# A change to a kernel

A Trainium2 kernel in Tile for eight cores. Each change is traced through the code before it is run; then its result is given, and at the end why.

## The inputs

From the reference program:

~~~python
kernel_name = 'mk_adj_preln_d2_adj_128_8f1b4a'
~~~

The reference program's inputs, by name, type and shape, before any split over the cores:

~~~text
x: bfloat16 [16, 1024, 128]
adj: bfloat16 [1024, 1024]
L0_gnn_weight: bfloat16 [128, 128]
L0_gnn_bias: bfloat16 [128]
L1_gnn_w3_w: bfloat16 [128, 256]
L1_gnn_w3_b: bfloat16 [128]
L1_gnn_u3_w: bfloat16 [128, 128]
L1_gnn_u3_b: bfloat16 [128]
L1_gnn_w4_w: bfloat16 [128, 256]
L1_gnn_w4_b: bfloat16 [128]
L1_gnn_w5_w: bfloat16 [128, 256]
L1_gnn_w5_b: bfloat16 [128]
L1_gnn_u5_w: bfloat16 [128, 128]
L1_gnn_u5_b: bfloat16 [128]
~~~

## The kernel

This version passes the check below.

~~~python
from contextlib import ExitStack
from concourse import bass, mybir
from concourse.libnrt import ArmIdentity
from concourse.masks import make_identity
from concourse.kernels.custom_comms.operand import get_peer_info
BF = mybir.dt.bfloat16
F16 = mybir.dt.float16
F32 = mybir.dt.float32
ENG = mybir.EngineType
ACT = mybir.ActivationFunctionType
ALU = mybir.AluOpType
EPS = 1e-5
N, D, NB, NT, NH = 1024, 128, 2, 8, 2
HN = N // NH
CH = 256
STEPS = 5
CORES = 8
ARMS = 128
def input_shard_spec():
    return {"x": (("core_a", "core_b", "hbm"), None, None)}
def kernel(tc, ins, outs):
    nc = tc.nc
    x, adj, out = ins["x"][:, :, :], ins["adj"][:, :], outs[0][:, :, :]
    pe, dve, act, pool, sp = nc.tensor, nc.vector, nc.scalar, nc.gpsimd, nc.sync
    with ExitStack() as es:
        cst = es.enter_context(tc.tile_pool(name="cst", bufs=1))
        wk = es.enter_context(tc.tile_pool(name="wk", bufs=3))
        ps = es.enter_context(tc.tile_pool(name="ps", bufs=1, space=bass.MemoryType.PSUM))
        ident = cst.tile([128, 128], BF, name="ident")
        identh = cst.tile([128, 128], F16, name="identh")
        make_identity(nc, identh[:])
        make_identity(nc, ident[:])
        eps = cst.tile([128, 1], F32, name="eps")
        nhalf = cst.tile([128, 2], F32, name="nhalf")
        warm = cst.tile([128, 1], F32, name="warm")
        dve.memset(eps[:], EPS)
        dve.memset(nhalf[:], -0.5)
        act.activation(out=warm[:], in_=eps[:], func=ACT.Sqrt)
        xs = [cst.tile([128, NT, D], BF, name=f"xs{b}") for b in range(NB)]
        adjT = [cst.tile([128, NT, HN], BF, name=f"adjT{hf}") for hf in range(NH)]
        x_v = x.rearrange("b (t p) d -> b p t d", p=128)
        w0 = cst.tile([128, D], BF, name="w0")
        w3 = cst.tile([128, 2 * D], BF, name="w3")
        w4 = cst.tile([128, 2 * D], BF, name="w4")
        w5 = cst.tile([128, 2 * D], BF, name="w5")
        u3 = cst.tile([128, D], BF, name="u3")
        u5 = cst.tile([128, D], BF, name="u5")
        b0 = cst.tile([128, D], BF, name="b0")
        bias = cst.tile([128, 5], BF, name="bias")
        sp.dma_start(out=xs[0][:, 0:4], in_=x_v[0, :, 0:4])
        sp.dma_start(out=xs[0][:, 4:8], in_=x_v[0, :, 4:8])
        sp.dma_start(out=xs[1][:], in_=x_v[1])
        sp.dma_start(out=b0[:], in_=ins["L0_gnn_bias"][:].rearrange("(a d) -> a d", a=1).broadcast_to([128, D]))
        sp.dma_start(out=w0[:], in_=ins["L0_gnn_weight"][:, :])
        for i in range(N // CH):
            sp.dma_start_transpose(out=adjT[i // 2][:, :, (i % 2) * CH:(i % 2 + 1) * CH], in_=adj[i * CH:(i + 1) * CH, :])
        for t, n in ((w4, "L1_gnn_w4_w"), (w5, "L1_gnn_w5_w"), (w3, "L1_gnn_w3_w"),
                     (u3, "L1_gnn_u3_w"), (u5, "L1_gnn_u5_w")):
            sp.dma_start(out=t[:], in_=ins[n][:, :])
        for i, n in enumerate(("w3_b", "w4_b", "w5_b", "u3_b", "u5_b")):
            sp.dma_start(out=bias[:, i:i + 1], in_=ins["L1_gnn_" + n][:].rearrange("(d a) -> d a", a=1))
        h0 = [cst.tile([128, NT, D], F16, name=f"h0{b}") for b in range(NB)]
        xb = cst.tile([128, NB, NT, D], F32, name="xb")
        x1 = cst.tile([128, NB, NT, D], F32, name="x1")
        hN = [[[cst.tile([128, 4, D], F16, name=f"hN{i}{b}{hf}") for hf in range(NH)] for b in range(NB)] for i in range(2)]
        hT = [[cst.tile([128, HN], F16, name=f"hT{b}{hf}") for hf in range(NH)] for b in range(NB)]
        class LN:
            def __init__(self, n, src, dst):
                self.n, self.src, self.dst = n, src, dst
                self.st = wk.tile([128, n, 6], F32, name=f"st{n}")
                self.mv = wk.tile([128, n, 2], F32, name=f"mv{n}")
                self.sd = wk.tile([128, n], F32, name=f"sd{n}")
                self.rs = wk.tile([128, n], F32, name=f"rs{n}")
                self.nm = wk.tile([128, n], F32, name=f"nm{n}")
            def bn(self, it):
                for i in it:
                    dve.bn_stats(out=self.st[:, i, :], in_=self.src(i))
            def aggr(self, it):
                for i in it:
                    dve.bn_aggr(out=self.mv[:, i, :], in_=self.st[:, i, :])
            def stats(self, it):
                self.bn(it)
                self.aggr(it)
            def sqrt(self):
                act.activation(out=self.sd[:], in_=self.mv[:, :, 1], func=ACT.Sqrt, bias=eps[:])
            def rstd_pool(self):
                pool.tensor_scalar_add(self.sd[:], self.mv[:, :, 1], EPS)
                pool.tensor_tensor(out=self.rs[:], in0=self.sd[:], in1=nhalf[:, :self.n], op=ALU.pow)
            def nmean(self):
                dve.scalar_tensor_tensor(out=self.nm[:], in0=self.mv[:, :, 0], scalar=-1.0, in1=self.rs[:],
                                         op0=ALU.mult, op1=ALU.mult)
            def rstd(self):
                dve.reciprocal(self.rs[:], self.sd[:])
            def coef(self):
                self.rstd()
                self.nmean()
            def norm_act(self, it):
                for i in it:
                    act.activation(out=self.dst(i), in_=self.src(i), func=ACT.Relu, bias=self.nm[:, i:i + 1],
                                   scale=self.rs[:, i:i + 1])
            def norm_ts(self, eng, it):
                for i in it:
                    if eng is pool:
                        pool.tensor_scalar(self.dst(i), self.src(i), self.rs[:, i:i + 1], self.nm[:, i:i + 1], op0=ALU.mult, op1=ALU.add)
                    else:
                        dve.tensor_scalar(self.dst(i), self.src(i), self.mv[:, i, 0:1], self.rs[:, i:i + 1], op0=ALU.subtract, op1=ALU.mult)
        mg, mt, ln2 = {}, {}, {}
        def mm(b, i, ks=range(NT), order=range(NT)):
            if (b, i) not in mg:
                mg[b, i] = ps.tile([128, 2, CH], F32, name=f"mg{b}{i}", tag=(("M0", "M1", "G0", "G1"), ("C0", "C1", "T0", "T1"))[b][i])
            for k in ks:
                pe.matmul(mg[b, i][:, 0], lhsT=h0[b][:, k], rhs=adjT[i // 2][:, k, (i % 2) * CH:(i % 2 + 1) * CH],
                          start=(k == order[0]), stop=(k == order[-1]))
        def mcopy(b, i):
            mt[b, i] = wk.tile([128, CH], BF, name="mT0")
            act.copy(mt[b, i][:], mg[b, i][:, 0])
        def w0_mm(b, i):
            for j in range(2):
                js = slice(j * 128, (j + 1) * 128)
                pe.matmul(mg[b, i][:, 1, js], lhsT=mt[b, i][:, js], rhs=w0[:], start=True, stop=True)
        def relu(b, i):
            h = hN[0][b][i // 2][:, 2 * (i % 2):2 * (i % 2) + 2]
            dve.tensor_scalar_max(h, h, 0.0)
        def x1_add(b, i):
            dve.tensor_add(x1[:, b, 2 * i:2 * i + 2], mg[b, i][:, 1].rearrange("p (t d) -> p t d", d=D), xb[:, b, 2 * i:2 * i + 2])
            ln2[b, i] = LN(2, lambda j: x1[:, b, 2 * i + j], lambda j: hN[0][b][i // 2][:, 2 * (i % 2) + j])
            ln2[b, i].stats(range(2))
        def xb_add(b, hf):
            pool.tensor_add(xb[:, b, hf * 4:hf * 4 + 4], xs[b][:, hf * 4:hf * 4 + 4],
                            b0[:].rearrange("p (a d) -> p a d", a=1).broadcast_to([128, 4, D]))
        w3s = cst.tile([128, D], F32, name="w3s")
        w4s = cst.tile([128, D], F32, name="w4s")
        wb = cst.tile([128, 3, D], F16, name="wb")
        bzp = cst.tile([128, 3], F32, name="bzp")
        bz = cst.tile([128, 3], F32, name="bz")
        wh = cst.tile([128, 3, 128], F16, name="wh")
        ub = cst.tile([128, 2, 128], BF, name="ub")
        def weights_pool():
            pool.tensor_add(w4s[:], w4[:, 0:D], w4[:, D:2 * D])
            pool.tensor_copy(wb[:, 0], w4s[:])
            pool.tensor_add(wb[:, 2], w5[:, 0:D], w5[:, D:2 * D])
            pool.tensor_add(w3s[:], w3[:, 0:D], w3[:, D:2 * D])
            pool.tensor_sub(wb[:, 1], w3s[:], w4s[:])
            pool.tensor_add(bzp[:, 1:2], bias[:, 1:2], bias[:, 3:4])
            pool.tensor_add(bzp[:, 0:1], bias[:, 0:1], bias[:, 3:4])
            pool.tensor_add(bzp[:, 2:3], bias[:, 2:3], bias[:, 4:5])
        def u_t():
            pb = ps.tile([128, 2, 128], BF, name="wpb", tag="M0")
            for j, u in enumerate((u3, u5)):
                pe.transpose(pb[:, j], u[:], ident[:])
            act.copy(ub[:], pb[:])
        ph = {}
        def w_t_mm():
            ph[0] = ps.tile([128, 3, 128], F16, name="wph", tag="G0")
            for j in range(3):
                pe.transpose(ph[0][:, j], wb[:, j], identh[:])
        def w_t_copy():
            act.copy(wh[:], ph[0][:])
        def h_t(b, hf):
            sp.dma_start_transpose(out=hT[b][hf][:].rearrange("p (a b) -> p a b", b=128),
                                   in_=hN[0][b][hf][:].rearrange("p a b -> p (a b)"))
        wT = {"w4": wh[:, 0], "wd": wh[:, 1], "w5": wh[:, 2], "u3": ub[:, 0], "u5": ub[:, 1]}
        class Unit:
            def __init__(self, s, b, hf):
                self.s, self.b, self.hf, self.h, self.done = s, b, hf, hT[b][hf][:], set()
                tags = "MGM" if s == 0 and b == 0 else "CGC" if s == 0 else "MGC"
                self.tag = {n: f"{g}{hf}" for n, g in zip("MGC", tags)}
            def psum(self, n):
                return ps.tile([128, HN], F32, name=n, tag=self.tag[n])[:]
            def prod(self, ts):
                hn = hN[self.s % 2][self.b]
                for t in ts:
                    if t == 0:
                        self.M = self.psum("M")
                    pe.matmul(self.M, lhsT=hn[t // 4][:, t % 4, :], rhs=adjT[self.hf][:, t, :], start=(t == 0), stop=(t == NT - 1))
            def copy(self):
                self.mT = wk.tile([128, HN], BF, name="mT")
                if self.s == 0:
                    act.copy(self.mT[:], self.M)
                else:
                    dve.tensor_copy(self.mT[:], self.M)
            def gate(self):
                self.G = self.psum("G")
                pe.matmul(self.G, lhsT=wT["u3"], rhs=self.h, start=True, stop=False)
                pe.matmul(self.G, lhsT=wT["w4"], rhs=self.mT[:], start=False, stop=True)
            def reset(self):
                self.r = wk.tile([128, HN], F16, name="r")
                act.activation(out=self.r[:], in_=self.G, func=ACT.Sigmoid, bias=bz[:, 1:2])
            def rest(self):
                s, b, hf, h = self.s, self.b, self.hf, self.h
                rh, z, hv, df = (wk.tile([128, HN], F16, name=n) for n in ("rh", "z", "hv", "df"))
                dve.tensor_mul(rh[:], self.r[:], h)
                pe.matmul(self.G, lhsT=wT["wd"], rhs=self.mT[:], start=False, stop=True, skip_group_check=True)
                act.activation(out=z[:], in_=self.G, func=ACT.Sigmoid, bias=bz[:, 0:1])
                C = self.psum("C")
                pe.matmul(C, lhsT=wT["w5"], rhs=self.mT[:], start=True, stop=False)
                pe.matmul(C, lhsT=wT["u5"], rhs=rh[:], start=False, stop=True)
                act.activation(out=hv[:], in_=C, func=ACT.Tanh, bias=bz[:, 2:3])
                dve.tensor_sub(df[:], hv[:], h)
                dve.tensor_mul(df[:], df[:], z[:])
                dve.tensor_add(h, df[:], h)
                hnext = hN[(s + 1) % 2][b][hf][:]
                if s < STEPS - 2 or b == 0:
                    sp.dma_start_transpose(out=hnext, in_=h)
                else:
                    T = ps.tile([128, HN], F16, name="T", tag=f"T{hf}")
                    for j in range(4):
                        pe.transpose(T[:, j * 128:(j + 1) * 128], h[:, j * 128:(j + 1) * 128], identh[:])
                    dve.tensor_copy(hnext, T[:].rearrange("p (t d) -> p t d", d=D))
            def finish(self):
                for n, f in (("prod", lambda: self.prod(range(NT))), ("copy", self.copy), ("gate", self.gate),
                             ("reset", self.reset), ("rest", self.rest)):
                    if n not in self.done:
                        f()
        first = [Unit(0, 0, hf) for hf in range(NH)]
        first[0].done = {"prod"}
        first[1].done = {"prod", "copy", "gate", "reset"}
        with tc.manual_schedule(engines={ENG.PE, ENG.DVE, ENG.Activation, ENG.Pool}):
            wp = ps.tile([128, 128], F32, name="wp", tag="T1")
            for j in range(17):
                pe.matmul(wp[:], lhsT=ident[:], rhs=xs[1][:, 0], start=True, stop=True)
            A, B = 0, 1
            R4 = range(4)
            la = [LN(4, lambda i, o=o: xs[0][:, o + i], lambda i, o=o: h0[0][:, o + i]) for o in (0, 4)]
            lb = [LN(4, lambda i, o=o: xs[1][:, o + i], lambda i, o=o: h0[1][:, o + i]) for o in (0, 4)]
            la[0].stats(R4)
            la[0].sqrt()
            la[1].bn(R4)
            la[0].coef()
            la[1].aggr(R4)
            la[0].norm_act((0, ))
            la[0].norm_ts(pool, (2, 3))
            la[1].sqrt()
            la[0].norm_act((1, ))
            lb[0].bn((0, ))
            la[1].coef()
            la[1].norm_act((3, ))
            la[1].norm_ts(pool, (2, ))
            la[1].norm_ts(dve, (0, 1))
            dve.tensor_scalar_max(h0[0][:, 2:7], h0[0][:, 2:7], 0.0)
            xb_add(0, 0)
            lb[0].bn((1, 2, 3))
            lb[0].aggr(R4)
            mm(A, 0)
            lb[0].sqrt()
            lb[1].bn((0, 1))
            lb[0].coef()
            lb[0].norm_act((0, 1))
            lb[0].norm_ts(pool, (2, 3))
            lb[1].bn((2, 3))
            lb[1].aggr(R4)
            lb[1].sqrt()
            mcopy(A, 0)
            dve.tensor_scalar_max(h0[1][:, 2:4], h0[1][:, 2:4], 0.0)
            lb[1].coef()
            mm(A, 1)
            lb[1].norm_act((3, ))
            lb[1].norm_ts(dve, (0, 1, 2))
            mcopy(A, 1)
            xb_add(0, 1)
            xb_add(1, 0)
            dve.tensor_scalar_max(h0[1][:, 4:7], h0[1][:, 4:7], 0.0)
            ready = (0, 1, 2, 3, 7, 4, 5, 6)
            mm(B, 0, ready[:4], ready)
            w0_mm(A, 0)
            mm(B, 1, ready[:4], ready)
            mm(B, 0, ready[4:5], ready)
            w0_mm(A, 1)
            mm(B, 0, ready[5:], ready)
            x1_add(A, 0)
            mcopy(B, 0)
            ln2[A, 0].sqrt()
            xb_add(1, 1)
            mm(A, 2)
            x1_add(A, 1)
            mcopy(A, 2)
            ln2[A, 1].sqrt()
            mm(B, 1, ready[4:], ready)
            ln2[A, 0].coef()
            ln2[A, 0].norm_act(range(2))
            w0_mm(A, 2)
            w0_mm(B, 0)
            mm(A, 3)
            x1_add(A, 2)
            mcopy(A, 3)
            ln2[A, 1].coef()
            first[1].prod(range(0, 2))
            w0_mm(A, 3)
            ln2[A, 2].sqrt()
            ln2[A, 1].norm_act(range(2))
            x1_add(A, 3)
            h_t(A, 0)
            mcopy(B, 1)
            ln2[A, 2].coef()
            ln2[A, 3].sqrt()
            ln2[A, 2].norm_act(range(2))
            mm(B, 2)
            first[1].prod(range(2, 3))
            w0_mm(B, 1)
            ln2[A, 3].coef()
            mcopy(B, 2)
            ln2[A, 3].norm_act(range(2))
            h_t(A, 1)
            x1_add(B, 0)
            weights_pool()
            mm(B, 3)
            u_t()
            first[1].prod(range(3, 5))
            w0_mm(B, 2)
            w_t_mm()
            mcopy(B, 3)
            x1_add(B, 1)
            ln2[B, 0].sqrt()
            w_t_copy()
            ln2[B, 1].sqrt()
            ln2[B, 0].coef()
            ln2[B, 0].norm_act(range(2))
            first[1].prod(range(5, 8))
            first[0].prod(range(0, 1))
            w0_mm(B, 3)
            first[0].prod(range(1, 8))
            first[1].copy()
            x1_add(B, 2)
            ln2[B, 1].coef()
            ln2[B, 2].sqrt()
            act.activation(out=warm[:], in_=eps[:], func=ACT.Sigmoid)
            act.copy(bz[:], bzp[:])
            ln2[B, 1].norm_ts(pool, range(2))
            x1_add(B, 3)
            ln2[B, 3].rstd_pool()
            relu(B, 1)
            h_t(B, 0)
            first[1].gate()
            first[1].reset()
            ln2[B, 2].rstd()
            ln2[B, 2].norm_ts(dve, range(2))
            relu(B, 2)
            ln2[B, 3].norm_ts(dve, range(2))
            relu(B, 3)
            h_t(B, 1)
        x1d = [tc.dram_tile([N, D], F32, name=f"x1d{b}") for b in range(NB)]
        x1p = [cst.tile([128, N // CH, 2, D], F32, name=f"x1p{b}") for b in range(NB)]
        for b in range(NB):
            sp.dma_start(out=x1d[b][:, :].rearrange("(t p) d -> p t d", p=128), in_=x1[:, b])
            sp.dma_start(out=x1p[b][:], in_=x1d[b][:, :].rearrange("(c p t) d -> p c t d", p=128, t=2))
        for s in range(STEPS - 1):
            for b in range(NB):
                for hf in range(NH):
                    u = first[hf] if s == 0 and b == 0 else Unit(s, b, hf)
                    u.finish()
        s = STEPS - 1
        every = [cst.tile([128, CORES, CH], BF, name=f"every{i}") for i in range(NB * N // CH + 1)]
        for e in every:
            pool.tensor_copy(e[:, 1, 0:1], hN[s % 2][1][0][:, 0, 0:1])
        ops, pieces = {}, []
        bank = {}
        def psum(i, c):
            if (i, c) not in bank:
                n = "MGCT"[i]
                f16 = i == 3 and not chunks[c][0]
                bank[i, c] = ps.tile([128, CH], F16 if f16 else F32, name=f"{n}l{c}", tag=f"{n}{c % 2}")
            return bank[i, c]
        chunks = [(b, hf, lo, w) for b in range(NB) for hf in range(NH) for lo, w in
                  (((0, 256), (256, 128), (384, 128)) if b == hf == 1 else ((0, 256), (256, 256)))]
        def chunk(c, b, hf, lo, w):
            sl, fr = slice(lo, lo + w), slice(0, w)
            c0, k = lo // CH * CH, (hf * HN + lo) // CH
            pp = slice((lo - c0) // 2, (lo - c0 + w) // 2)
            h = hT[b][hf][:, sl]
            mT, r, rh, z, hv, df = (cst.tile([128, w], BF if n == "mT" else F16, name=f"{n}{c}")
                                    for n in ("mT", "r", "rh", "z", "hv", "df"))
            res = every[c][:, 0]
            pieces.append((b, k, pp, res))
            f = w / 256
            t_pe, t_act, t_dve = 0.131 * f, 0.143 + 0.215 * f, 0.068 + 0.134 * f
            def op(name, eng, dur, deps, emit):
                ops[c, name] = (eng, dur, [(c, d) if isinstance(d, str) else d for d in deps], emit)
            def mm(i, w_, rhs, **kw):
                pe.matmul(psum(i, c)[:, fr], lhsT=wT[w_], rhs=rhs, **kw)
            def prod(t):
                pe.matmul(psum(0, c)[:, fr], lhsT=hN[s % 2][b][t // 4][:, t % 4, :], rhs=adjT[hf][:, t, sl],
                          start=(t == 0), stop=(t == NT - 1))
            def tr(t):
                o = psum(3, c)[pp, t * 128:(t + 1) * 128]
                if b:
                    pe.matmul(o, lhsT=df[:, t::2], rhs=identh[:], start=True, stop=False)
                    pe.matmul(o, lhsT=hv[:, t::2], rhs=identh[:], start=False, stop=True)
                else:
                    pe.transpose(o, hv[:, t::2], identh[:])
            def old(name):
                return [(c - 2, name)] if c > 1 else []
            for t in range(NT):
                op(f"M{t}", "PE", t_pe, [f"M{t - 1}"] if t else old("cp"), lambda t=t: prod(t))
            op("cp", "ACT", 0.16 + 0.104 * f, ["M7"], lambda: act.copy(mT[:], psum(0, c)[:, fr]))
            op("u3", "PE", t_pe, old("z"), lambda: mm(1, "u3", h, start=True, stop=False))
            op("w4", "PE", t_pe, ["cp", "u3"], lambda: mm(1, "w4", mT[:], start=False, stop=True))
            op("r", "ACT", t_act, ["w4"], lambda: act.activation(out=r[:], in_=psum(1, c)[:, fr], func=ACT.Sigmoid, bias=bz[:, 1:2]))
            op("rh", "DVE", t_dve, ["r"], lambda: dve.tensor_mul(rh[:], r[:], h))
            op("wd", "PE", t_pe, ["r"], lambda: mm(1, "wd", mT[:], start=False, stop=True, skip_group_check=True))
            op("z", "ACT", t_act, ["wd"], lambda: act.activation(out=z[:], in_=psum(1, c)[:, fr], func=ACT.Sigmoid, bias=bz[:, 0:1]))
            op("w5", "PE", t_pe, ["cp"] + old("hv"), lambda: mm(2, "w5", mT[:], start=True, stop=False))
            op("u5", "PE", t_pe, ["w5", "rh"], lambda: mm(2, "u5", rh[:], start=False, stop=True))
            op("hv", "ACT", t_act, ["u5"], lambda: act.activation(out=hv[:], in_=psum(2, c)[:, fr], func=ACT.Tanh, bias=bz[:, 2:3]))
            if b:
                op("zh", "DVE", t_dve, ["z"], lambda: dve.tensor_mul(df[:], z[:], h))
                op("df", "DVE", t_dve, ["zh"], lambda: dve.tensor_sub(df[:], h, df[:]))
                op("h", "DVE", t_dve, ["hv", "z"], lambda: dve.tensor_mul(hv[:], z[:], hv[:]))
            else:
                op("df", "DVE", t_dve, ["hv"], lambda: dve.tensor_sub(df[:], hv[:], h))
                op("zv", "DVE", t_dve, ["df", "z"], lambda: dve.tensor_mul(df[:], df[:], z[:]))
                op("h", "DVE", t_dve, ["zv"], lambda: dve.tensor_add(hv[:], df[:], h))
            for t in range(2):
                op(f"T{t}", "PE", 0.131 if b else 0.066, ["h", "df"] + ([f"T{t - 1}"] if t else old("res")), lambda t=t: tr(t))
            op("res", "DVE", 0.335, ["T0", "T1"], lambda: dve.tensor_add(
                res[pp].rearrange("p (t d) -> p t d", d=D),
                psum(3, c)[pp].rearrange("p (t d) -> p t d", d=D), x1p[b][pp, k]))
        for c, x in enumerate(chunks):
            chunk(c, *x)
        def schedule():
            gap = {"PE": 0.19, "ACT": 0.17, "DVE": 0.14}
            def lag(d, o):
                e = ops[d][0]
                return gap[e] if e != ops[o][0] else 0.125 if e == "DVE" else 0.0
            users = {o: [u for u in ops if o in ops[u][2]] for o in ops}
            path, store = {}, 0.0
            stores = {}
            for c in reversed(range(len(chunks))):
                store += 1.46 * chunks[c][3] / 256
                stores[c] = store
            def tail(o):
                if o not in path:
                    path[o] = ops[o][1] + max([tail(u) + lag(o, u) for u in users[o]] +
                                              ([3.3 + stores[o[0]]] if o[1] == "res" else []))
                return path[o]
            free = {"PE": 0.0, "ACT": 0.0, "DVE": 0.0}
            start, end, left = {}, {}, list(ops)
            while left:
                best = None
                for o in left:
                    eng, dur, deps, _ = ops[o]
                    if any(d not in end for d in deps):
                        continue
                    key = (max([free[eng]] + [end[d] + lag(d, o) for d in deps]), -tail(o))
                    if best is None or key < best[0]:
                        best = (key, o)
                o = best[1]
                start[o], end[o] = best[0][0], best[0][0] + ops[o][1]
                free[ops[o][0]] = end[o]
                left.remove(o)
            return sorted(ops, key=lambda o: start[o])
        with tc.manual_schedule(engines={ENG.PE, ENG.DVE, ENG.Activation}):
            for o in schedule():
                ops[o][3]()
        pa_of = {}
        for k in range(ARMS):
            a = ArmIdentity(k, n=ARMS)
            pa_of[a.logical] = a.pa
        out_v = out.rearrange("(r b) (c p t) d -> b c p r (t d)", b=NB, p=128, t=2)
        with tc.collective(replica_groups=[list(range(CORES))], sems=len(pieces), shared_outs=[e[:, 1:] for e in every]) as cc:
            for arm in tc.SwitchCoreId([ENG.Pool, ENG.SP], n=ARMS):
                rank = arm.logical % CORES
                root = pa_of[arm.logical - rank]
                if rank == 0:
                    cc.wait_entry_barrier(synchronizes=[])
                for i, (b, c, ps_, res) in enumerate(pieces):
                    if rank:
                        peer = get_peer_info(arm.pa, root)
                        cc.remote_dma(every[i][ps_, rank, :], res[ps_], remote_sem=cc.sems[i], pid=peer.peer_pid,
                                      routing_id=peer.peer_routing_id, dma_engine_mask=peer.peer_dma_mask)
                    else:
                        total = sum(bin(get_peer_info(pa_of[arm.logical + k], root).peer_dma_mask).count("1")
                                    for k in range(1, CORES))
                        cc.wait_inc(cc.sems[i], total, acquire=[every[i][ps_, 1:]])
                        sp.dma_start(out=out_v[b, c, ps_], in_=every[i][ps_])
~~~

## The check

Each version is built for the chip and then run in the instruction-level simulator with its race detector on. The run must end, and the outputs must be finite and agree with the reference within bounds. A version can fail by a data race, a semaphore race, a deadlock, NaN or inf, wrong values, a read of memory that it has not written, or a refusal by the build. The simulator fills memory that was never written with NaN and refuses most reads of bytes that still belong to an earlier tile. Tile gives a tile its slot at its first write; tiles of one tag take their slots in the order in which the code first writes them, while other ready work may be reordered; a deadlock over slots is found when the kernel is built.

## Change 1, to the kernel above

~~~diff
--- before.py
+++ after.py
@@ -179,25 +179,37 @@
                     act.copy(self.mT[:], self.M)
                 else:
                     dve.tensor_copy(self.mT[:], self.M)
-            def gate(self):
+            def u3(self):
                 self.G = self.psum("G")
                 pe.matmul(self.G, lhsT=wT["u3"], rhs=self.h, start=True, stop=False)
+            def w4(self):
                 pe.matmul(self.G, lhsT=wT["w4"], rhs=self.mT[:], start=False, stop=True)
+            def tile(self, n):
+                return wk.tile([128, HN], F16, name=n)
             def reset(self):
-                self.r = wk.tile([128, HN], F16, name="r")
+                self.r = self.tile("r")
                 act.activation(out=self.r[:], in_=self.G, func=ACT.Sigmoid, bias=bz[:, 1:2])
-            def rest(self):
+            def rh(self):
+                self.rht = self.tile("rh")
+                dve.tensor_mul(self.rht[:], self.r[:], self.h)
+            def wd(self):
+                pe.matmul(self.G, lhsT=wT["wd"], rhs=self.mT[:], start=False, stop=True, skip_group_check=True)
+            def update(self):
+                self.z = self.tile("z")
+                act.activation(out=self.z[:], in_=self.G, func=ACT.Sigmoid, bias=bz[:, 0:1])
+            def w5(self):
+                self.C = self.psum("C")
+                pe.matmul(self.C, lhsT=wT["w5"], rhs=self.mT[:], start=True, stop=False)
+            def u5(self):
+                pe.matmul(self.C, lhsT=wT["u5"], rhs=self.rht[:], start=False, stop=True)
+            def cand(self):
+                self.hv = self.tile("hv")
+                act.activation(out=self.hv[:], in_=self.C, func=ACT.Tanh, bias=bz[:, 2:3])
+            def state(self):
                 s, b, hf, h = self.s, self.b, self.hf, self.h
-                rh, z, hv, df = (wk.tile([128, HN], F16, name=n) for n in ("rh", "z", "hv", "df"))
-                dve.tensor_mul(rh[:], self.r[:], h)
-                pe.matmul(self.G, lhsT=wT["wd"], rhs=self.mT[:], start=False, stop=True, skip_group_check=True)
-                act.activation(out=z[:], in_=self.G, func=ACT.Sigmoid, bias=bz[:, 0:1])
-                C = self.psum("C")
-                pe.matmul(C, lhsT=wT["w5"], rhs=self.mT[:], start=True, stop=False)
-                pe.matmul(C, lhsT=wT["u5"], rhs=rh[:], start=False, stop=True)
-                act.activation(out=hv[:], in_=C, func=ACT.Tanh, bias=bz[:, 2:3])
-                dve.tensor_sub(df[:], hv[:], h)
-                dve.tensor_mul(df[:], df[:], z[:])
+                df = self.tile("df")
+                dve.tensor_sub(df[:], self.hv[:], h)
+                dve.tensor_mul(df[:], df[:], self.z[:])
                 dve.tensor_add(h, df[:], h)
                 hnext = hN[(s + 1) % 2][b][hf][:]
                 if s < STEPS - 2 or b == 0:
@@ -207,14 +219,12 @@
                     for j in range(4):
                         pe.transpose(T[:, j * 128:(j + 1) * 128], h[:, j * 128:(j + 1) * 128], identh[:])
                     dve.tensor_copy(hnext, T[:].rearrange("p (t d) -> p t d", d=D))
-            def finish(self):
-                for n, f in (("prod", lambda: self.prod(range(NT))), ("copy", self.copy), ("gate", self.gate),
-                             ("reset", self.reset), ("rest", self.rest)):
-                    if n not in self.done:
-                        f()
-        first = [Unit(0, 0, hf) for hf in range(NH)]
-        first[0].done = {"prod"}
-        first[1].done = {"prod", "copy", "gate", "reset"}
+            def gates(self):
+                for f in (self.copy, self.u3, self.w4, self.reset, self.rh, self.wd, self.update, self.w5, self.u5, self.cand,
+                          self.state):
+                    f()
+        second = [Unit(0, 1, hf) for hf in range(NH)]
+        U0, U1 = (Unit(0, 0, hf) for hf in range(NH))
         with tc.manual_schedule(engines={ENG.PE, ENG.DVE, ENG.Activation, ENG.Pool}):
             wp = ps.tile([128, 128], F32, name="wp", tag="T1")
             for j in range(17):
@@ -284,7 +294,7 @@
             x1_add(A, 2)
             mcopy(A, 3)
             ln2[A, 1].coef()
-            first[1].prod(range(0, 2))
+            U1.prod(range(0, 2))
             w0_mm(A, 3)
             ln2[A, 2].sqrt()
             ln2[A, 1].norm_act(range(2))
@@ -295,7 +305,7 @@
             ln2[A, 3].sqrt()
             ln2[A, 2].norm_act(range(2))
             mm(B, 2)
-            first[1].prod(range(2, 3))
+            U1.prod(range(2, 3))
             w0_mm(B, 1)
             ln2[A, 3].coef()
             mcopy(B, 2)
@@ -305,7 +315,7 @@
             weights_pool()
             mm(B, 3)
             u_t()
-            first[1].prod(range(3, 5))
+            U1.prod(range(3, 5))
             w0_mm(B, 2)
             w_t_mm()
             mcopy(B, 3)
@@ -315,29 +325,53 @@
             ln2[B, 1].sqrt()
             ln2[B, 0].coef()
             ln2[B, 0].norm_act(range(2))
-            first[1].prod(range(5, 8))
-            first[0].prod(range(0, 1))
+            U1.prod(range(5, 8))
+            U0.prod(range(0, 1))
             w0_mm(B, 3)
-            first[0].prod(range(1, 8))
-            first[1].copy()
+            U0.prod(range(1, 8))
+            U1.copy()
             x1_add(B, 2)
             ln2[B, 1].coef()
             ln2[B, 2].sqrt()
             act.activation(out=warm[:], in_=eps[:], func=ACT.Sigmoid)
             act.copy(bz[:], bzp[:])
+            U0.copy()
             ln2[B, 1].norm_ts(pool, range(2))
             x1_add(B, 3)
             ln2[B, 3].rstd_pool()
             relu(B, 1)
             h_t(B, 0)
-            first[1].gate()
-            first[1].reset()
+            U1.u3()
+            U1.w4()
+            U1.reset()
+            U0.u3()
+            U1.w5()
+            second[0].prod(range(4))
+            U0.w4()
+            U0.reset()
+            second[0].prod(range(4, 5))
+            U1.wd()
+            U1.update()
+            second[0].prod(range(5, 6))
             ln2[B, 2].rstd()
             ln2[B, 2].norm_ts(dve, range(2))
             relu(B, 2)
             ln2[B, 3].norm_ts(dve, range(2))
             relu(B, 3)
             h_t(B, 1)
+            U1.rh()
+            U1.u5()
+            U1.cand()
+            U0.w5()
+            U0.wd()
+            U0.rh()
+            second[0].prod(range(6, 7))
+            U0.u5()
+            U0.cand()
+            U0.update()
+            second[0].prod(range(7, 8))
+            U1.state()
+            U0.state()
         x1d = [tc.dram_tile([N, D], F32, name=f"x1d{b}") for b in range(NB)]
         x1p = [cst.tile([128, N // CH, 2, D], F32, name=f"x1p{b}") for b in range(NB)]
         for b in range(NB):
@@ -346,8 +380,11 @@
         for s in range(STEPS - 1):
             for b in range(NB):
                 for hf in range(NH):
-                    u = first[hf] if s == 0 and b == 0 else Unit(s, b, hf)
-                    u.finish()
+                    if s or b:
+                        u = Unit(s, b, hf) if s else second[hf]
+                        if s or hf:
+                            u.prod(range(NT))
+                        u.gates()
         s = STEPS - 1
         every = [cst.tile([128, CORES, CH], BF, name=f"every{i}") for i in range(NB * N // CH + 1)]
         for e in every:
~~~

### Trace

1. The hunks, in order.
- `Unit`: `gate` becomes `u3` and `w4`. `rest` becomes `rh`, `wd`, `update`, `w5`, `u5`, `cand`, `state`. The wk names `r`, `rh`, `z`, `hv`, `df` now go through `tile(n)`, and PSUM still comes from `psum("G")` and `psum("C")`.
- `finish` and `first` go. `gates`, `second` (units (0,1,0) and (0,1,1)), `U0` and `U1` come.
- `first[1].prod(...)` and `first[0].prod(...)` become `U1.prod` and `U0.prod`, with the same ranges.
- The end of the manual block gains `U0.copy()`, all the gates of U0 and U1, and `second[0].prod` in pieces (0-3, 4, 5, 6, 7), touching tags M0, M1, G0, G1, C0.
- The step loop skips s=0, b=0, and skips `prod` for `second[0]`.

2. Do the split methods keep the arithmetic? `u3` opens G with start=True, `w4` adds, `reset` reads, `wd` adds with start=False, and `update` reads. `w5` opens C, `u5` adds, and `cand` reads. `state` computes df = hv - h, times z, plus h. That is the old order of operations inside a unit. The names `rht`, `z`, `hv`, `C` are set on `self` before they are used: `rh` precedes `u5`, `update` and `cand` precede `state`. `u3` as a method does not hide the weight tile `u3`, and the method body uses `wT["u3"]`. The arithmetic is unchanged.

3. PSUM slots, one per tag. With "MGM" U0 has M on M0, G on G0, C on M0; U1 has M1, G1, M1.
- M0: mg[A,0], `wpb` (read by `act.copy(ub[:], pb[:])`), U0.M (read by `U0.copy`), U0.C at `U0.w5()`.
- M1: mg[A,1], U1.M (read by `U1.copy`), U1.C at `U1.w5()`.
- G0: mg[A,2], `wph` (read by `w_t_copy`), U0.G. G1: mg[A,3], U1.G.
- C0: mg[B,0] (read by `x1_add(B, 0)`), then second[0].M at its first `prod`.

Each earlier tile's last reader stands before the next tile's first write in the code, and on its engine nothing ahead of it waits for that later write. For U0.C on M0, `U0.copy()` comes after `act.copy(bz[:], bzp[:])` and needs only U0.prod, issued earlier on PE. No slot cycle is found.

4. Could two open groups in one bank clear each other's bits? A `first_mm` clears a whole bank per quadrant, as the Trainium skill's page "PSUM — Partial Sum Buffer" states. While second[0].M is open in C0, the interleaved matmuls go to G1, M1, G0 and M0. No other group opens in C0, so that clearing does not reach it.

5. wk slots, three per name. mT: U1, U0, second[0], then second[1] takes U1's slot. U1's mT is last read by `U1.w5` or `U1.wd`, both in the manual block. r, rh, z, hv and df each have two users inside the block. No fourth tile waits on a reader that stands behind it.

6. Who writes what `second[0].prod` reads? The line is `lhsT=hn[t // 4][:, t % 4, :]` with hn = hN[0][1], since s=0 and b=1. The writers are the LN destinations `hN[0][b][i // 2][:, 2 * (i % 2) + j]`.
- t=0,1: hN[0][1][0][:,0:2], written by `ln2[B, 0].norm_act(range(2))`, well before.
- t=2,3: hN[0][1][0][:,2:4], written by `ln2[B, 1].norm_ts(pool, range(2))` and clamped by `relu(B, 1)`, both above `h_t(B, 0)`, so before `second[0].prod(range(4))`.
- t=4: hN[0][1][1][:,0]. With i=2, i//2=1 and 2*(2%2)+0=0, so the writer is ln2[B,2] with j=0.
- t=5: hN[0][1][1][:,1], from ln2[B,2] with j=1.
- t=6,7: hN[0][1][1][:,2:4], from ln2[B,3].

7. Where do those writes stand? The new order reads: `second[0].prod(range(4))`, `U0.w4()`, `U0.reset()`, `second[0].prod(range(4, 5))`, `U1.wd()`, `U1.update()`, `second[0].prod(range(5, 6))`, and only then `ln2[B, 2].rstd()`, `ln2[B, 2].norm_ts(dve, range(2))`, `relu(B, 2)`. So the matmuls for t=4 and t=5 are written above the instructions that produce their stationary operand.

8. Is there any earlier writer of hN[0][1][1]? `x1_add(B, 2)` constructs ln2[B,2] and calls only `stats`, which writes st and mv. `relu(B, 1)` has i//2 = 0, hence the other tile. ln2[B,3] is normalised even later. The step DMAs into `hnext` at s=0 write hN[1], not hN[0]. hN tiles are separate cst tiles under their own names, so no earlier generation fills them. Nothing has written this tile at t=4.

9. Could dependency tracking turn the order round? Dependencies are taken from the order in which accesses are traced. A read traced first followed by a write is a write-after-read: `norm_ts` would wait for the matmul, not the matmul for `norm_ts`. The manual schedule fixes PE's own order too. Hence on every schedule t=4 reads hN[0][1][1][:,0,:] before its first write, and its bytes are NaN in the simulator or have no owner yet. There is no race, since the two are ordered, in the wrong direction.

10. The rest. `second[0].prod(range(6, 7))` and `(7, 8)` stand after `relu(B, 3)`, so their data are written. `U1.rh`, `U0.rh` and the `u3` matmuls read hT[0][*], loaded by `h_t(A, *)` earlier. `U0.w4()` follows `U0.copy()`. `state` at b=0 takes the DMA branch to hN[1][0][hf], as before. In the loop at s=0, `second[0]` skips `prod` with all eight pieces issued, while `second[1]` runs its own on C1, whose mg[B,1] was last read by `x1_add(B, 1)`. These places close.

11. Weighing. One fault is certain on every schedule: t=4, then t=5, of `second[0].prod` read half of hN[0][1][1] before `ln2[B, 2].norm_ts` writes it. Whether the builder itself objects to a read of a tile with no first write is not shown in the printed lines. A refusal or a stall at build is a lesser possibility. The forecast is a read of never-written memory, met at the t=4 matmul.

Verdict before the run: it reads memory that it has not written, or goes out of bounds (chance of passing: 4 in 100).

### Result

The version read memory that it had not written, or went out of bounds.

~~~text
concourse.bass_interp.WorkerFailure: Worker process crashed during simulation: 1 (exit code 1), 2 (exit code 1), 3 (exit code 1), 4 (exit code 1), 5 (exit code 1), 6 (exit code 1), 7 (exit code 1), 8 (exit code 1)
Worker 1 raised RuntimeError: Attempt to read data for sbuf tensor hN011_157 (id: 30) accessed memory that's uninitialized
(The other workers' errors are in this exception's `raised`, and on stderr.)
~~~

## Trying a fix

Steps 6 to 9 found it: the message's `hN011_157` is hN[0][1][1], still unwritten when `second[0].prod(range(4, 5))` reads it; `range(5, 6)` repeats the slip. Both pieces must follow `ln2[B, 2].norm_ts` and `relu(B, 2)`, so they move there, still inside the interleaved block.

~~~diff
--- before.py
+++ after.py
@@ -350,11 +350,10 @@
             U0.w4()
             U0.reset()
-            second[0].prod(range(4, 5))
             U1.wd()
             U1.update()
-            second[0].prod(range(5, 6))
             ln2[B, 2].rstd()
             ln2[B, 2].norm_ts(dve, range(2))
             relu(B, 2)
+            second[0].prod(range(4, 6))
             ln2[B, 3].norm_ts(dve, range(2))
             relu(B, 3)
~~~

Tiles t=4 and t=5 are now read after both their normalisation and their clamp, and t=6 and t=7 already follow `relu(B, 3)`. PE now waits there for DVE, but the DVE lines up to `relu(B, 2)` need no later matmul, so no cycle arises. The accumulation keeps its order in C0, and no tile or slot is added. A hidden fault in the newly interleaved gates is the remaining risk, and a small one. Chance of passing: 90 in 100.

The patched version passed the check.

The run confirms that no read of unwritten memory remains and that the newly interleaved gates pass in simulation; the patched version was not run on a chip. The patch cures the fault, with both pieces placed directly behind the clamp they need. It gives up a small part of the interleaving: t=4 and t=5 are now one piece, behind `U1.wd()`. Pieces 6 and 7 needed no mending.

## Why change 1 failed

The deciding rule is Tile's: a read waits for writes traced before it, and a write traced later is ordered behind the read. Before the change the whole product of unit (0, 1, 0) stood in the step loop, after the manual block that holds every write to hN[0][1] whose values it reads. On a chip the two matmuls would take whatever SBUF held there as their stationary operand and add the products into second[0].M.

The trace in hindsight. The forecast was right. Steps 6 and 7 decided it, and step 8 shut out any other writer.

Step 2 says "That is the old order of operations inside a unit". That holds for `gates`, but not for the hand-ordered block: U0 runs `w5`, `wd`, `rh`, `u5`, `cand`, `update`, and U1 runs `w5` before `wd`. This is harmless, since each value is still made before it is used. Step 1 says that the block gains all the gates of U0 and U1, but `first[1].gate()` and `first[1].reset()` already stood there, so for U1 it gains only the steps after `reset`; nothing turned on this.

Step 11's doubt is settled: the build did not refuse the read or stall, and the simulator reported it. The patched version's pass supports the slot and bank closings of steps 3 to 5 in simulation, because the patch shifts only two pieces of `second[0].prod` and leaves the order in which tiles of each tag are first written.

To carry over. When a matmul group is split and its pieces are hoisted into a hand-ordered block, map each piece's index to the tile and columns it reads, and check that their writer stands above that piece; under Tile a read written first is not made to wait for the later write.
